# A change to a kernel

A Trainium2 kernel in raw Bass. Each change is traced through the code before it is run; then its result is given, and at the end why.

## The inputs

From the reference program:

~~~python
kernel_name = 'mk_gnn_resnorm_d1_gnn_r8_62d724'
~~~

The reference program's inputs, by name, type and shape:

~~~text
x: float32 [8192, 256]
src: int32 [131072]
dst: int32 [131072]
edge_attr_64: float32 [131072, 64]
L0_gnn_w_e: float32 [64, 256]
L0_gnn_b_e: float32 [256]
L0_gnn_w1: float32 [256, 256]
L0_gnn_b1: float32 [256]
L0_gnn_w2: float32 [256, 256]
L0_gnn_b2: float32 [256]
L0_gnn_bn1_g: float32 [256]
L0_gnn_bn1_b: float32 [256]
L0_gnn_in_w: float32 [768, 256]
L0_gnn_in_b: float32 [768]
L0_gnn_out_w: float32 [256, 256]
L0_gnn_out_b: float32 [256]
L0_gnn_bn2_g: float32 [256]
L0_gnn_bn2_b: float32 [256]
L0_gnn_m_w1: float32 [256, 512]
L0_gnn_m_b1: float32 [512]
L0_gnn_m_w2: float32 [512, 256]
L0_gnn_m_b2: float32 [256]
L0_gnn_bn3_g: float32 [256]
L0_gnn_bn3_b: float32 [256]
~~~

## The kernel

This version passes the check below. Parts that the changes do not touch are left out, as marked.

~~~python
from contextlib import ExitStack
import concourse.bass as bass
from concourse import mybir
fp32 = mybir.dt.float32
f32r = mybir.dt.float32r
i32 = mybir.dt.int32
ALU = mybir.AluOpType
ACT = mybir.ActivationFunctionType
AX = mybir.AxisListType
N, C, E, ED = 8192, 256, 131072, 64
H, NPG = 4, 32
DH = C // H
CC = C // 128
P = 128
TG = 8
GE = TG * P
NG = E // GE
PG = TG // 2
NP = NG * PG
IT = 32
GI = NG // IT
# ... lines 22 to 32 stand in the diff
NV = 30
NODE_STEPS = 20
# ... lines 35 to 40 stand in the diff
    pass
def gnn_layer(nc, t, out):
# ... lines 43 to 45 left out
    k.oT_dram = nc.dram_tensor("oT_dram", (IT, P, CC, NB), fp32, kind="Internal").ap()
    with ExitStack() as ctx:
        def sb(name, shape, dt=fp32):
            return ctx.enter_context(nc.sbuf_tensor(name, shape, dt))
        k.bank = [ctx.enter_context(nc.psum_tensor(f"bank{n}", [P, 512], fp32)) for n in range(8)]
        k.EA, k.G, k.X = k.bank[0:3], k.bank[3:5], k.bank[5:8]
        k.aggT = sb("aggT", [P, CC, N])
        k.ident, k.iota = sb("ident", [P, P]), sb("iota", [P, P])
        k.even, k.eps = sb("even", [P, 1]), sb("eps", [P, 1])
        k.vecT = sb("vecT", [P, NV])
        k.s12 = sb("s12", [P, 8])
        k.c0, k.c3, k.mb1 = sb("c0", [P, CC]), sb("c3", [P, CC]), sb("mb1", [P, 4])
        k.fold = sb("fold", [P, CC])
        k.base_i, k.bad_i = sb("base_i", [P, P], i32), sb("bad_i", [P, 1], i32)
# ... lines 60 to 90 stand in the diff
        k.rstd, k.fix = sb("rstd", [P, 2]), sb("fix", [P, 2])
        program(nc, k)
def program(nc, k):
    t, EA, G, X = k.t, k.EA, k.G, k.X
    aggT, ident, vecT, s12 = k.aggT, k.ident, k.vecT, k.s12
    xg, ea, mh, ml, onehot = k.xg, k.ea, k.mh, k.ml, k.onehot
    with ExitStack() as ctx:
        def sem(name):
# ... lines 99 to 109 stand in the diff
        s_ea = [sem(f"s_edge_attr_{n}") for n in range(NEA)]
        s_xg = [sem(f"s_gathered_{n}") for n in range(NX)]
        s_seed, s_prod, s_mh, s_ml = (sem(n) for n in ("s_x_seeded", "s_ea_product", "s_msg_high",
                                                       "s_msg_low"))
# ... lines 114 to 127 stand in the diff
        s_xn = [sem(f"s_x_rows_{n}") for n in range(2)]
# ... lines 129 to 135 stand in the diff
        out_blocks = k.out.rearrange("(i b p) c -> i p b c", b=2, p=P)
        @block.sync
        def _(sp):
            def load_ea(n):
                if n >= NEA:
# ... lines 141 to 150 stand in the diff
                sp.dma_start(aggT[:, :, i * NB:(i + 1) * NB],
                             t["xT"][i, :, :, :]).then_inc(s_pre[i % 2], 16)
            sp.dma_start(k.srcs[:, 0:8 * TG], t["srcs"][:, 0:8 * TG]).then_inc(s_src, 16)
            sp.dma_start(k.dst_g[:, :], t["dst_g"]).then_inc(s_dstg, 16)
            load_ea(0)
            sp.dma_start(k.dst_p[:, :, :], t["dst_p"]).then_inc(s_dstp, 16)
            sp.dma_start(k.srcs[:, 8 * TG:], t["srcs"][:, 8 * TG:]).then_inc(s_src2, 16)
# ... lines 158 to 161 left out
            for slot in range(SLOTS):
# ... lines 163 to 178 stand in the diff
                                     ).then_inc(s_xn[j % 2], 16)
                    if step == 19:
                        sp.wait_ge(s_y, j + 1)
                        sp.dma_start(out_blocks[j, :, :, :], k.y[:, j % 2, :, :]
                                     ).then_inc(s_out[j % 2], 16)
# ... lines 184 to 190 stand in the diff
                general_sync(nc, k, g, sp)
            stored()
        @block.gpsimd
        def _(pool):
            nc.gpsimd.memset(ident[:, :], 0.0).then_inc(s_ident, 1)
# ... lines 196 to 203 left out
            for q in range(NP):
# ... lines 205 to 208 left out
                if q >= NX:
                    pool.wait_ge(s_seed, q - NX + 1)
# ... lines 211 to 217 stand in the diff
                pool.wait_ge(s_go, 1)
                general_pool(nc, k, g, pool)
        @block.scalar
# ... lines 221 to 227 stand in the diff
            act.dma_start(k.owT[:, :, :], t["out_w"]).then_inc(s_ow, 16)
            act.dma_start(k.w1[:, :, :], t["w1"]).then_inc(s_w1, 16)
# ... lines 230 to 247 stand in the diff
                if n >= 1:
                    act.wait_ge(s_aggT, n)
                nc.scalar.copy(k.agg[:, :], G[n % 2][:, 0:C]).then_inc(s_agg, 1)
# ... lines 251 to 255 left out
            def attention(i, p):
                if p == 3:
                    act.wait_ge(s_q, i + 1)
                    if i >= 1:
                        act.wait_ge(s_sc, i)
                    biased(k.qT, X[1], vecT[:, V_INB:V_INB + 2], ACT.Identity).then_inc(s_qc, 1)
                if p == 7:
                    act.wait_ge(s_kk, i + 1)
                    biased(k.kT, X[0], vecT[:, V_INB + 2:V_INB + 4], ACT.Identity
                           ).then_inc(s_kc, 1)
                if p == 12:
                    act.wait_ge(s_v, i + 1)
                    if i >= 1:
                        act.wait_ge(s_av, i)
                    nc.scalar.copy(k.vn[:, :, :].rearrange("p b c -> p (b c)"), X[0][:, :]
                                   ).then_inc(s_vc, 1)
                if p == 10:
                    act.wait_ge(s_dif, i + 1)
                    nc.scalar.activation(k.ex[:, :, :], k.dif[:, :, :], ACT.Exp,
                                         scale=DH ** -0.5).then_inc(s_exp, 1)
                if p == 14:
                    act.wait_ge(s_av, i + 1)
# ... lines 278 to 289 stand in the diff
                if step == 1:
                    act.wait_ge(s_p1, j + 1)
                    if j >= 1:
                        act.wait_ge(s_p2, j)
                    biased(k.h1, A, vecT[:, V_B1:V_B1 + 2], ACT.Relu).then_inc(s_h1, 1)
                if step == 6:
                    act.wait_ge(s_o, j + 1)
                    if j >= 1:
                        act.wait_ge(s_p4, j)
                    else:
                        act.wait_ge(s_bias, 1)
                    for c in range(CC):
                        ins = nc.scalar.activation(k.z[:, c, :], k.o[:, c, :], ACT.Identity,
                                                   bias=k.c3[:, c:c + 1], scale=s12[:, 4 + c:5 + c])
                    ins.then_inc(s_z, 1)
                if step in (8, 10):
                    half = step // 2 - 4
                    act.wait_ge(s_p3, 2 * j + half + 1)
                    if j >= 1:
                        act.wait_ge(s_p4, j)
                    biased(k.h2[:, 2 * half:2 * half + 2, :], B,
                           k.mb1[:, 2 * half:2 * half + 2], ACT.Relu).then_inc(s_h2, 1)
                if step == 17:
                    act.wait_ge(s_mv, j + 1)
                    if j >= 1:
                        act.wait_ge(s_rs, 3 * j)
                    nc.scalar.activation(k.logv[:, :], k.mv[:, :, 1], ACT.Ln, bias=k.eps[:, 0:1]
                                         ).then_inc(s_log, 1)
                    act.wait_ge(s_log, j + 1)
                    nc.scalar.activation(k.root[:, :], k.logv[:, :], ACT.Exp, scale=-0.5
# ... lines 320 to 331 stand in the diff
                    attention(i, p)
                if 1 <= i <= IT:
                    attention(i - 1, p + PI)
                for j, step in nodes_in(slot):
                    node(j, step)
            with act.If(act.value_load(k.bad_i[0:1, 0:1], min_val=0, max_val=1) > 0):
                act.wait_ge(s_go, 1)
                general_scalar(nc, k, g, act)
        @block.vector
        def _(dve):
            made = [0]
            def step_of(ins):
                ins.then_inc(s_own, 1)
# ... lines 345 to 357 stand in the diff
            settle()
            step_of(nc.vector.tensor_scalar(base, lo, float(N - P), None, ALU.min))
            settle()
# ... lines 361 to 371 left out
            nc.vector.tensor_tensor(bad, bad, off, ALU.max).then_inc(s_base, 1)
            dve.wait_ge(s_baseT, 1)
            dve.wait_ge(s_dstp, 16)
            step_of(nc.vector.tensor_tensor(
                k.rel[:, :, :], k.dst_p[:, :, :],
# ... lines 377 to 392 stand in the diff
                    dve.wait_ge(s_ow, 16)
                    dve.wait_ge(s_w2, 16)
                    dve.wait_ge(s_m2, 16)
# ... lines 396 to 400 left out
                    ins.then_inc(s_scaled, 1)
# ... lines 402 to 432 left out
                if slot == 6:
                    dve.wait_ge(s_mc, 1)
                    nc.vector.tensor_tensor(k.mb1[:, :], X[2][:, 4:8], vecT[:, V_MB1:V_MB1 + 4],
# ... lines 436 to 442 stand in the diff
                if n >= 2:
                    dve.wait_ge(s_seg, 4 * (n - 1))
                nc.vector.tensor_tensor(
                    onehot[:, n % 2, :, :],
                    G[n % 2][:, 2 * P:3 * P].unsqueeze(1).to_broadcast([P, TG, P]),
                    k.rel[:, n, :].unsqueeze(2).to_broadcast([P, TG, P]),
                    ALU.is_equal).then_inc(s_hot, 1)
            def add_agg(n):
                at = nc.vector.value_load(k.base_i[0:1, n:n + 1], min_val=0, max_val=N - P)
                dve.wait_ge(s_aggT, n + 1)
                if n >= 1:
                    dve.wait_ge(s_added, n)
# ... lines 455 to 461 left out
            def attention(i, p):
                scores = [X[n][:, 0:H * NPG].rearrange("p (h n) -> p h n", n=NPG)
                          for n in (0, 2)]
                if p == 9:
                    dve.wait_ge(s_sc, i + 1)
                    for n in range(2):
                        ins = nc.vector.tensor_reduce(k.mx[:, H * n:H * n + H], scores[n],
                                                      AX.X, ALU.max)
                    ins.then_inc(s_soft, 1)
                    dve.wait_ge(s_soft, 4 * i + 1)
                    for n in range(2):
                        ins = nc.vector.tensor_tensor(
                            k.dif[:, H * n:H * n + H, :], scores[n],
                            k.mx[:, H * n:H * n + H].unsqueeze(2).to_broadcast([P, H, NPG]),
                            ALU.subtract)
                    ins.then_inc(s_dif, 1)
                if p == 11:
                    dve.wait_ge(s_exp, i + 1)
                    nc.vector.tensor_reduce(k.sm[:, :], k.ex[:, :, :], AX.X, ALU.add
                                            ).then_inc(s_soft, 1)
                    dve.wait_ge(s_soft, 4 * i + 2)
                    nc.vector.reciprocal(k.rs[:, :], k.sm[:, :]).then_inc(s_soft, 1)
                    dve.wait_ge(s_soft, 4 * i + 3)
                    nc.vector.tensor_tensor(k.prob[:, :, :], k.ex[:, :, :],
                                            k.rs[:, :].unsqueeze(2).to_broadcast([P, 2 * H, NPG]),
                                            ALU.mult).then_inc(s_soft, 1)
                    dve.wait_ge(s_soft, 4 * i + 4)
                    if i >= 1:
                        dve.wait_ge(s_av, i)
                    nc.vector.transpose(k.probT[:, :, :].rearrange("p h n -> p (h n)"),
                                        k.prob[:, :, :].rearrange("p h n -> p (h n)")
                                        ).then_inc(s_prob, 1)
            def node(j, step):
                A, B, D = X if j < IT - 1 else EA
                if step == 5:
                    dve.wait_ge(s_p2, j + 1)
# ... lines 498 to 506 stand in the diff
                    dve.wait_ge(s_p4, j + 1)
# ... lines 508 to 510 left out
                    nc.vector.tensor_tensor(k.r[:, :, :].rearrange("p b c -> p (b c)"), D[:, :],
                                            k.xn[:, j % 2, :, :].rearrange("p b c -> p (b c)"),
                                            ALU.add).then_inc(s_r, 1)
                if step == 16:
                    dve.wait_ge(s_r, j + 1)
# ... lines 516 to 522 left out
                if step == 18:
# ... lines 524 to 531 left out
                    nc.vector.scalar_tensor_tensor(k.rstd[:, :], k.fix[:, :], 1.5, k.root[:, :],
                                                   ALU.add, ALU.mult).then_inc(s_rs, 1)
# ... lines 534 to 536 left out
                    for b in range(2):
                        ins = nc.vector.tensor_scalar(k.y[:, j % 2, b, :], k.r[:, b, :],
                                                      k.mv[:, b, 0:1], k.rstd[:, b:b + 1],
                                                      ALU.subtract, ALU.mult)
# ... lines 541 to 548 stand in the diff
                        add_agg(n - 2)
                    if n < NG:
# ... lines 551 to 561 left out
        def _(pe):
# ... lines 563 to 572 left out
            ins.then_inc(s_set, 1)
            pe.wait_ge(s_base, 1)
            nc.tensor.transpose(X[0][:, 0:P], k.lohi[:, 2:3].to_broadcast([P, P]), ident[:, :])
# ... lines 576 to 613 stand in the diff
                ins.then_inc(s_aggT, 1)
            def weights(slot):
                if slot == 4:
                    pe.wait_ge(s_scaled, 1)
                    pe.wait_ge(s_vec, 16)
                    for b in range(CC):
                        ins = product(X[2][:, b:b + 1], CC,
                                      lambda c: k.owT[:, c, b * P:(b + 1) * P],
                                      lambda c: vecT[:, V_INB + 4 + c:V_INB + 5 + c])
                    ins.then_inc(s_fold, 1)
                if slot == 6:
                    pe.wait_ge(s_c0, 1)
                    pe.wait_ge(s_m1, 16)
                    for b in range(4):
                        ins = product(X[2][:, 4 + b:5 + b], CC,
                                      lambda c: k.m1[:, c, b * P:(b + 1) * P],
# ... lines 630 to 645 stand in the diff
                                  lambda c: k.iwT[:, c, o:o + P], lambda c: xT[:, c, :])
                    if b == 1:
                        ins.then_inc((s_q, s_kk)[n], 1)
                if p in (10, 11):
# ... lines 650 to 655 left out
                    if b == 1:
                        ins.then_inc(s_v, 1)
# ... lines 658 to 667 stand in the diff
                            col = (2 * b + c) * NPG
                            for n in range(4):
                                o = b * P + n * NPG
                                ins = nc.tensor.matmul(
                                    X[2 * (h % 2)][n * NPG:(n + 1) * NPG, col:col + NPG],
                                    k.qT[at:at + DH, c, o:o + NPG], k.kT[at:at + DH, c, o:o + NPG],
                                    start=True, stop=True)
                    ins.then_inc(s_sc, 1)
# ... lines 676 to 683 stand in the diff
                                r = slice(n * NPG, (n + 1) * NPG)
                                ins = nc.tensor.matmul(
                                    X[1][r, b * C + h * DH:b * C + (h + 1) * DH],
# ... lines 687 to 727 stand in the diff
                        ins.then_inc(s_p2, 1)
# ... lines 729 to 739 stand in the diff
                        ins = product(B[:, b * NB:(b + 1) * NB], CC,
                                      lambda c: k.m1[:, c, col:col + P], lambda c: k.o[:, c, :])
                    ins.then_inc(s_p3, 1)
# ... lines 743 to 749 stand in the diff
                    row = slice(b * P, (b + 1) * P)
                    to = D[:, b * C:(b + 1) * C]
                    product(to, 4, lambda c: k.h2[:, c, row], lambda c: k.m2[:, c, :], stop=False)
                    for c in range(CC):
                        ins = nc.tensor.matmul(to[:, c * P:(c + 1) * P], k.z[:, c, row],
# ... lines 755 to 776 stand in the diff
class General:
    TILES, BLOCKS = E // P, N // P
    def __init__(self, sem):
        self.init, self.load, self.x, self.rows, self.store = (sem(n) for n in (
            "s_init", "s_tile_loaded", "s_x_rows_g", "s_sum_rows", "s_rows_stored"))
        self.below, self.we, self.dst, self.T, self.featT, self.prod = (sem(n) for n in (
            "s_below", "s_we_g", "s_dst_cast", "s_tile_transposed", "s_featT", "s_product"))
        self.msg, self.sum, self.new, self.chain, self.free = (sem(n) for n in (
# ... lines 785 to 790 left out
        self.p3, self.h2, self.p4, self.norm, self.y, self.out = (sem(n) for n in (
            "s_g_m1", "s_g_h2", "s_g_m2", "s_g_norm", "s_g_y", "s_g_stored"))
        self.log, self.root = sem("s_g_log"), sem("s_g_root")
    @staticmethod
    def buffers(k):
        b = Kept()
        rows = k.xg
        b.rows_x, b.rows_s, b.msg = rows[:, 0, 0:C], rows[:, 0, C:2 * C], rows[:, 1, 0:C]
        b.block_rows, b.we = rows[:, 1, C:2 * C], rows[:, 2, 0:C]
        b.same, b.same_low = rows[:, 2, C:C + P], rows[:, 2, C + P:C + 2 * P]
        b.below, b.feat, b.featT = rows[:, 3, 0:P], rows[:, 3, P:P + ED], rows[:, 3, 2 * P:3 * P]
        b.dst_f, b.to_f, b.earlier = (rows[:, 4, n:n + 1] for n in range(3))
        b.src_i, b.dst_i, b.to_i = (k.dst_g[:, n:n + 1] for n in range(3))
        return b
def general_sync(nc, k, g, sp):
    b, t = General.buffers(k), k.t
    for n in range(4):
        sp.dma_start(k.sum_dram.rearrange("(n p r) c -> n p (r c)", n=4, p=P)[n, :, :],
                     t["x"].rearrange("(n p r) c -> n p (r c)", n=4, p=P)[n, :, :]
# ... lines 810 to 816 stand in the diff
            sp.dma_start(to, of[bass.ds(n * P, P)].rearrange("(p a) -> p a", a=1)
                         ).then_inc(g.load, 16)
        sp.dma_start(b.feat, t["edge_attr"][bass.ds(n * P, P), :]).then_inc(g.load, 16)
    sp.wait_ge(g.store, 16 * g.TILES)
    with sp.Fori(0, g.BLOCKS) as n:
        sp.wait_ge(g.placed, n + 1)
        sp.dma_start(b.block_rows, k.sum_dram[bass.ds(n * P, P), :]).then_inc(g.block, 16)
    x_blocks = t["x"].rearrange("(i b p) c -> i p b c", b=2, p=P)
# ... lines 825 to 833 stand in the diff
        sp.wait_ge(g.y, j + 1)
        sp.dma_start(out_blocks[bass.ds(j, 1), :, :, :].rearrange("a p b c -> (a p) b c"),
                     k.y[:, 0, :, :]).then_inc(g.out, 16)
    sp.wait_ge(g.out, 16 * IT + 16)
# ... lines 838 to 860 left out
    b, X = General.buffers(k), k.X
# ... lines 862 to 885 left out
def general_vector(nc, k, g, dve):
    b, X, bank = General.buffers(k), k.X, k.bank
# ... lines 888 to 891 left out
    with dve.Fori(0, g.TILES) as n:
# ... lines 893 to 915 left out
        nc.vector.tensor_tensor(b.rows_s, bank[3][:, 0:C], b.rows_s, ALU.add).then_inc(g.new, 1)
    dve.sem_inc(g.placed, 1)
# ... lines 918 to 922 left out
    dve.sem_inc(g.out, 16)
    with dve.Fori(0, IT) as j:
# ... lines 925 to 931 stand in the diff
# ... lines 932 to 936 left out
        dve.sem_inc(g.turn, 1)
# ... lines 938 to 960 left out
def general_tensor(nc, k, g, pe):
    b, X, bank, ident = General.buffers(k), k.X, k.bank, k.ident
# ... lines 963 to 986 left out
    with pe.Fori(0, IT) as j:
        pe.wait_ge(g.nl, 48 * j + 48)
        pe.sem_inc(g.turn, 1)
# ... lines 990 to 995 left out
        pe.sem_inc(g.turn, 1)
# ... lines 997 to 1003 stand in the diff
        pe.wait_ge(g.o, j + 1)
        pe.sem_inc(g.turn, 1)
# ... lines 1006 to 1009 left out
        pe.wait_ge(g.h2, j + 1)
# ... lines 1011 to 1020 left out
def kernel(**inputs):
# ... lines 1022 to 1025 left out
    def w(name):
        return np.asarray(inputs["L0_gnn_" + name])
    def by_row(a):
        return a.reshape(-1, P, a.shape[-1]).transpose(1, 0, 2)
    x, src, dst, ea = (np.asarray(inputs[n]) for n in ("x", "src", "dst", "edge_attr_64"))
    vectors = ("in_b", "b1", "b2", "bn1_g", "bn1_b", "out_b", "bn2_g", "bn2_b", "m_b1", "m_b2",
               "bn3_g", "bn3_b")
    laid = {
        "x": x, "src": src, "dst": dst, "edge_attr": ea,
        "xT": x.reshape(IT, NB, CC, P).transpose(0, 3, 2, 1),
        "srcs": src.reshape(NG * TG, P).T,
        "dst_g": dst.reshape(NG, GE),
# ... lines 1038 to 1044 stand in the diff
        "w1": by_row(w("w1")), "w2": by_row(w("w2")), "m1": by_row(w("m_w1")),
# ... lines 1046 to 1058 left out
~~~

## The check

Each version is built for the chip and then run in the instruction-level simulator with its race detector on. The run must end, and the outputs must be finite and agree with the reference within bounds. A version can fail by a data race, a semaphore race, a deadlock, NaN or inf, wrong values, a read of memory that it has not written, or a refusal by the build. The simulator fills memory that was never written with NaN and refuses most reads of bytes that still belong to an earlier tile.

## Change 1, to the kernel above

~~~diff
--- before.py
+++ after.py
@@ -22,11 +22,12 @@
 PI = GI * PG
 NB = N // IT
 NX = 8
-NEA = 3
+NEA = 4
 AHEAD = 3
 SLACK = 2
 BN_SCALE = 1.0 / (1.0 + 1e-5) ** 0.5
 LN_EPS = 1e-5
+BANK = [p % 3 for p in range(PI - 1)] + [1]
 PER = N // NG
 V_INB, V_B1, V_B2, V_G1, V_A1, V_OB, V_G2, V_A2, V_MB1, V_MB2, V_G3, V_A3 = (
     0, 6, 8, 10, 12, 14, 16, 18, 20, 24, 26, 28)
@@ -35,6 +36,10 @@
 LAST_START = 4 * (NG - 1) + 11
 NODE_START = [PI * (j + 2) for j in range(IT - 1)] + [LAST_START]
 SLOTS = LAST_START + NODE_STEPS
+def bank_of(q):
+    return BANK[q % PI]
+def last_in_bank(q):
+    return max((o for o in range(max(q - 4, 0), q) if bank_of(o) == bank_of(q)), default=None)
 def nodes_in(slot):
     return [(j, slot - at) for j, at in enumerate(NODE_START) if 0 <= slot - at < NODE_STEPS]
 class Kept:
@@ -60,31 +65,30 @@
         k.lohi = sb("lohi", [P, 6])
         k.srcs = sb("srcs", [P, NG * TG], i32)
         k.rel = sb("rel", [P, NG, TG])
-        k.dst_g, k.dst_p = sb("dst_g", [P, GE], i32), sb("dst_p", [P, NG, TG], i32)
         k.we = sb("we", [P, C])
-        k.be_raw = sb("be_raw", [2, 2, C])
-        k.be = sb("be", [2, 2, C], f32r)
-        k.ones = sb("ones", [2, P], f32r)
+        k.be_rows = sb("be_rows", [P, C])
         k.iwT, k.owT = sb("iwT", [P, CC, 3 * C]), sb("owT", [P, CC, C])
         k.w1, k.w2 = sb("w1", [P, CC, C]), sb("w2", [P, CC, C])
         k.m1, k.m2 = sb("m1", [P, CC, 2 * C]), sb("m2", [P, 4, C])
-        k.gammas = sb("gammas", [P, 3, C])
         k.xg = sb("xg", [P, NX, 2 * C])
         k.ea = sb("ea", [P, NEA, 4 * P])
         k.mh, k.ml = sb("mh", [P, 4, 2 * C], f32r), sb("ml", [P, 4, 2 * C], f32r)
         k.onehot = sb("onehot", [P, 2, TG, P], f32r)
         k.agg = sb("agg", [P, C])
-        k.xT = sb("xT", [P, 3, CC, NB])
+        k.xT, k.xo = sb("xT", [P, CC, NB]), sb("xo", [P, CC, NB])
         k.qT, k.kT = sb("qT", [P, CC, NB]), sb("kT", [P, CC, NB])
         k.vn = sb("vn", [P, 2, C])
         k.dif, k.ex = sb("dif", [P, 2 * H, NPG]), sb("ex", [P, 2 * H, NPG])
         k.prob, k.probT = sb("prob", [P, 2 * H, NPG]), sb("probT", [P, 2 * H, NPG])
         k.mx, k.sm, k.rs = sb("mx", [P, 2 * H]), sb("sm", [P, 2 * H]), sb("rs", [P, 2 * H])
         k.on = sb("on", [P, 2 * C])
-        k.oT = sb("oT", [P, 2, CC, NB])
+        k.oT = sb("oT", [P, CC, NB])
         k.h1, k.o, k.z = sb("h1", [P, CC, NB]), sb("o", [P, CC, NB]), sb("z", [P, CC, NB])
         k.h2 = sb("h2", [P, 4, NB])
         k.xn, k.y = sb("xn", [P, 2, 2, C]), sb("y", [P, 2, 2, C])
+        k.dst_g = k.h2[:, :, :].rearrange("p c n -> p (c n)").bitcast(i32)
+        k.dst_p = k.y[:, :, :, :].rearrange("p a b (g t) -> p (a b g) t", t=TG).bitcast(i32)
+        k.gammas = k.xn[:, :, :, :].rearrange("p a b c -> p (a b) c")[:, 0:3, :]
         k.r = sb("r", [P, 2, C])
         k.stats, k.mv = sb("stats", [P, 2, 6]), sb("mv", [P, 2, 2])
         k.logv, k.root = sb("logv", [P, 2]), sb("root", [P, 2])
@@ -99,11 +103,11 @@
             return ctx.enter_context(nc.semaphore(name))
         s_src, s_src2, s_dstg, s_dstp = (sem(f"s_{n}_loaded") for n in (
             "src", "src_rest", "dst_groups", "dst_tiles"))
-        s_we, s_be, s_vec, s_in, s_ow, s_w1, s_w2, s_m1, s_m2, s_gam = (
-            sem(f"s_{n}_loaded") for n in ("we", "be", "vectors", "in_w", "out_w", "w1", "w2",
+        s_we, s_ber, s_vec, s_in, s_ow, s_w1, s_w2, s_m1, s_m2, s_gam = (
+            sem(f"s_{n}_loaded") for n in ("we", "be_rows", "vectors", "in_w", "out_w", "w1", "w2",
                                            "m1", "m2", "gammas"))
         s_ident, s_set, s_own = sem("s_ident"), sem("s_banks_set"), sem("s_setup_chain")
-        s_base, s_baseT, s_beh = sem("s_base_made"), sem("s_base_spread"), sem("s_be_split")
+        s_base, s_baseT = sem("s_base_made"), sem("s_base_spread")
         s_scaled, s_fold, s_c0, s_mc = (sem(n) for n in ("s_weights_scaled", "s_v_bias_folded",
                                                          "s_c0_made", "s_m1_c0"))
         s_bias = sem("s_biases_made")
@@ -114,14 +118,14 @@
         s_hot, s_seg, s_agg, s_aggT, s_added = (sem(n) for n in (
             "s_onehot", "s_pair_summed", "s_agg_copied", "s_agg_transposed", "s_agg_added"))
         s_pre = [sem(f"s_agg_preloaded_{n}") for n in range(2)]
-        s_xT = [sem(f"s_xT_loaded_{n}") for n in range(3)]
+        s_xT, s_xo = sem("s_xT_loaded"), sem("s_xT_loaded_for_out")
         s_q, s_qc, s_kk, s_kc, s_v, s_vc = (sem(n) for n in (
             "s_q", "s_q_copied", "s_k", "s_k_copied", "s_v", "s_v_copied"))
         s_sc, s_dif, s_exp, s_prob, s_soft = (sem(n) for n in (
             "s_scores", "s_scores_shifted", "s_exp", "s_probs", "s_softmax_chain"))
         s_av, s_on, s_oT, s_oc = (sem(n) for n in ("s_o", "s_o_copied", "s_o_transposed",
                                                    "s_oT_copied"))
-        s_ost = [sem(f"s_oT_stored_{n}") for n in range(2)]
+        s_ost = sem("s_oT_stored")
         s_p1, s_h1, s_p2, s_o, s_z = (sem(n) for n in ("s_w1_product", "s_h1", "s_w2_product",
                                                        "s_out_made", "s_z"))
         s_p3, s_h2, s_p4 = sem("s_m1_product"), sem("s_h2"), sem("s_m2_product")
@@ -129,7 +133,7 @@
         s_r, s_st, s_mv, s_log, s_root, s_rs, s_y = (sem(n) for n in (
             "s_row", "s_stats", "s_variance", "s_log_variance", "s_root", "s_rstd_chain", "s_y"))
         s_out = [sem(f"s_out_stored_{n}") for n in range(2)]
-        s_go = sem("s_general_go")
+        s_go, s_turn = sem("s_general_go"), sem("s_product_turn")
         g = General(sem)
         block = ctx.enter_context(nc.Block())
         x_blocks = t["x"].rearrange("(i b p) c -> i p b c", b=2, p=P)
@@ -141,10 +145,13 @@
                     sp.wait_ge(s_prod, 2 * (n - NEA) + 2)
                 sp.dma_start(ea[:, n % NEA, :], t["ea"][n, :, :]).then_inc(s_ea[n % NEA], 16)
             def load_xT(i):
-                if i >= 3:
-                    sp.wait_ge(s_o, i - 2)
-                    sp.wait_ge(s_v, i - 2)
-                sp.dma_start(k.xT[:, i % 3, :, :], t["xT"][i, :, :, :]).then_inc(s_xT[i % 3], 16)
+                if i >= 1:
+                    sp.wait_ge(s_v, i)
+                sp.dma_start(k.xT[:, :, :], t["xT"][i, :, :, :]).then_inc(s_xT, 16)
+            def load_xo(j):
+                if j >= 1:
+                    sp.wait_ge(s_o, j)
+                sp.dma_start(k.xo[:, :, :], t["xT"][j, :, :, :]).then_inc(s_xo, 16)
             def preload(i):
                 if i >= 2:
                     sp.wait_ge(s_pre[i % 2], 16 * (i // 2))
@@ -163,16 +170,18 @@
                 i, p = slot // PI, slot % PI
                 if slot % PG == 2 and slot // PG + 2 < NG:
                     load_ea(slot // PG + 2)
-                if p == 3 and 1 <= i <= IT:
+                if p == 8 and 1 <= i <= IT:
+                    load_xo(i - 1)
                     sp.wait_ge(s_oc, i)
-                    sp.dma_start(k.oT_dram[i - 1, :, :, :], k.oT[:, (i - 1) % 2, :, :]
-                                 ).then_inc(s_ost[(i - 1) % 2], 16)
+                    sp.dma_start(k.oT_dram[i - 1, :, :, :], k.oT[:, :, :]).then_inc(s_ost, 16)
                 if p == 6 and i + AHEAD < IT:
                     preload(i + AHEAD)
                 if p == 12 and i + 1 < IT:
                     load_xT(i + 1)
                 for j, step in nodes_in(slot):
                     if step == 5:
+                        if j == 0:
+                            sp.wait_ge(s_scaled, 1)
                         if j >= 2:
                             sp.wait_ge(s_r, j - 1)
                         sp.dma_start(k.xn[:, j % 2, :, :], x_blocks[j, :, :, :]
@@ -184,7 +193,7 @@
             def stored():
                 for n in range(2):
                     sp.wait_ge(s_out[n], 16 * (IT // 2))
-                    sp.wait_ge(s_ost[n], 16 * (IT // 2))
+                sp.wait_ge(s_ost, 16 * IT)
             with sp.If(sp.value_load(k.bad_i[0:1, 0:1], min_val=0, max_val=1) > 0):
                 stored()
                 sp.sem_inc(s_go, 1)
@@ -211,7 +220,8 @@
                 for n in range(2):
                     at = 2 * q + n
                     pool.indirect_dma_start(
-                        xg[:, q % NX, n * C:(n + 1) * C], None, t["x"],
+                        xg[:, q % NX, n * C:(n + 1) * C], None,
+                        t["x"],
                         bass.IndirectOffsetOnAxis(k.srcs[:, at:at + 1], 0)
                     ).then_inc(s_xg[q % NX], 16)
             with pool.If(pool.value_load(k.bad_i[0:1, 0:1], min_val=0, max_val=1) > 0):
@@ -221,7 +231,7 @@
         def _(act):
             nc.scalar.preload_act_table_set("natural_log_exp_and_others")
             act.dma_start(k.we[:, :], t["we"]).then_inc(s_we, 16)
-            act.dma_start(k.be_raw[:, :, :], t["be"]).then_inc(s_be, 16)
+            act.dma_start(k.be_rows[:, :], t["be_rows"]).then_inc(s_ber, 16)
             act.dma_start(vecT[:, :], t["vec"]).then_inc(s_vec, 16)
             act.dma_start(k.iwT[:, :, :], t["in_w"]).then_inc(s_in, 16)
             act.dma_start(k.gammas[:, :, :], t["gammas"]).then_inc(s_gam, 16)
@@ -230,18 +240,11 @@
             act.dma_start(k.w2[:, :, :], t["w2"]).then_inc(s_w2, 16)
             act.dma_start(k.m1[:, :, :], t["m1"]).then_inc(s_m1, 16)
             act.dma_start(k.m2[:, :, :], t["m2"]).then_inc(s_m2, 16)
-            def seed(q):
-                act.wait_ge(s_xg[q % NX], 32 * (q // NX + 1))
-                if q >= 3:
-                    act.wait_ge(s_ml, q - 2)
-                else:
-                    act.wait_ge(s_set, 1)
-                nc.scalar.copy(EA[q % 3][:, :], xg[:, q % NX, :]).then_inc(s_seed, 1)
             def high(q):
                 act.wait_ge(s_prod, q // 2 + 1)
                 if q >= 4:
                     act.wait_ge(s_seg, q - 3)
-                nc.scalar.activation(mh[:, q % 4, :], EA[q % 3][:, :], ACT.Relu
+                nc.scalar.activation(mh[:, q % 4, :], EA[bank_of(q)][:, :], ACT.Relu
                                      ).then_inc(s_mh, 1)
             def copy_agg(n):
                 act.wait_ge(s_seg, 4 * n + 4)
@@ -278,12 +281,12 @@
                     if i >= 1:
                         act.wait_ge(s_oT, i)
                     nc.scalar.copy(k.on[:, :], X[1][:, :]).then_inc(s_on, 1)
-                if p == PI:
+                if p == PI + 5:
                     act.wait_ge(s_oT, i + 1)
-                    if i >= 2:
-                        act.wait_ge(s_p2, i - 1)
-                        act.wait_ge(s_ost[i % 2], 16 * (i // 2))
-                    nc.scalar.copy(k.oT[:, i % 2, :, :].rearrange("p c n -> p (c n)"), X[1][:, :]
+                    if i >= 1:
+                        act.wait_ge(s_p2, i)
+                        act.wait_ge(s_ost, 16 * i)
+                    nc.scalar.copy(k.oT[:, :, :].rearrange("p c n -> p (c n)"), X[1][:, :]
                                    ).then_inc(s_oc, 1)
             def node(j, step):
                 A, B, D = X if j < IT - 1 else EA
@@ -320,12 +323,8 @@
                                          ).then_inc(s_root, 1)
             for slot in range(SLOTS):
                 i, p = slot // PI, slot % PI
-                if slot % 2 == 0 and slot < NP:
-                    seed(slot)
                 if 2 <= slot < NP + 2:
                     high(slot - 2)
-                if slot % 2 == 1 and slot < NP:
-                    seed(slot)
                 if slot % PG == 3 and 1 <= slot // PG <= NG:
                     copy_agg(slot // PG - 1)
                 if i < IT:
@@ -345,13 +344,27 @@
                 made[0] += 1
             def settle():
                 dve.wait_ge(s_own, made[0])
+            def seed(q):
+                dve.wait_ge(s_xg[q % NX], 32 * (q // NX + 1))
+                if last_in_bank(q) is None:
+                    dve.wait_ge(s_set, 1)
+                else:
+                    dve.wait_ge(s_ml, last_in_bank(q) + 1)
+                nc.vector.tensor_tensor(
+                    EA[bank_of(q)][:, :].rearrange("p (t c) -> p t c", c=C),
+                    k.be_rows[:, :].unsqueeze(1).to_broadcast([P, 2, C]),
+                    xg[:, q % NX, :].rearrange("p (t c) -> p t c", c=C), ALU.add
+                ).then_inc(s_seed, 1)
             lo, hi, base, bad, span, off = (k.lohi[:, n:n + 1] for n in range(6))
             dve.wait_ge(s_ident, 4)
             for n in range(2):
                 ins = nc.vector.tensor_copy(G[n][:, 2 * P:3 * P], k.iota[:, :])
             step_of(ins)
-            nc.vector.tensor_scalar(k.ones[:, :], ident[0:2, :], 0.0, 1.0, ALU.mult, ALU.add)
             nc.vector.memset(k.eps[:, :], LN_EPS)
+            dve.wait_ge(s_ber, 16)
+            dve.wait_ge(s_ber, 16)
+            seed(0)
+            seed(1)
             dve.wait_ge(s_dstg, 16)
             nc.vector.tensor_reduce(hi, k.dst_g[:, :], AX.X, ALU.max)
             step_of(nc.vector.tensor_reduce(lo, k.dst_g[:, :], AX.X, ALU.min))
@@ -377,16 +390,8 @@
                 X[0][:, 0:P].unsqueeze(2).to_broadcast([P, NG, TG]), ALU.subtract))
             nc.vector.tensor_copy(k.base_i[:, :], X[0][:, 0:P])
             step_of(nc.vector.tensor_reduce(span, X[0][:, P:2 * P], AX.X, ALU.max))
-            dve.wait_ge(s_be, 16)
-            step_of(nc.vector.tensor_copy(k.be[:, :, :], k.be_raw[:, :, :]))
             settle()
             nc.vector.tensor_copy(k.bad_i[:, :], span)
-            step_of(nc.vector.tensor_tensor(k.be_raw[:, :, :], k.be_raw[:, :, :],
-                                            k.be[:, :, :].bitcast(fp32), ALU.subtract))
-            settle()
-            nc.vector.scalar_tensor_tensor(k.be[:, :, :], k.be[:, :, :].bitcast(fp32),
-                                           ident[0:2, 0:1], k.be_raw[:, :, :], ALU.mult, ALU.add
-                                           ).then_inc(s_beh, 1)
             def weights(slot):
                 if slot == 3:
                     dve.wait_ge(s_gam, 16)
@@ -436,7 +441,7 @@
                                             ALU.add).then_inc(s_bias, 1)
             def low(q):
                 dve.wait_ge(s_mh, q + 1)
-                nc.vector.scalar_tensor_tensor(ml[:, q % 4, :], EA[q % 3][:, :], 0.0,
+                nc.vector.scalar_tensor_tensor(ml[:, q % 4, :], EA[bank_of(q)][:, :], 0.0,
                                                mh[:, q % 4, :].bitcast(fp32), ALU.max,
                                                ALU.subtract).then_inc(s_ml, 1)
             def make_onehot(n):
@@ -498,9 +503,10 @@
                     if j >= 1:
                         dve.wait_ge(s_p3, 2 * j)
                         dve.wait_ge(s_z, j)
+                    dve.wait_ge(s_xo, 16 * (j + 1))
                     for c in range(CC):
                         ins = nc.vector.scalar_tensor_tensor(
-                            k.o[:, c, :], k.xT[:, j % 3, c, :], s12[:, 6 + c:7 + c],
+                            k.o[:, c, :], k.xo[:, c, :], s12[:, 6 + c:7 + c],
                             D[:, c * NB:(c + 1) * NB], ALU.mult, ALU.add)
                     ins.then_inc(s_o, 1)
                 if step == 15:
@@ -541,8 +547,12 @@
                     ins.then_inc(s_y, 1)
             for slot in range(SLOTS):
                 i, p = slot // PI, slot % PI
+                if slot % 2 == 0 and 2 <= slot < NP:
+                    seed(slot)
                 if 2 <= slot < NP + 2:
                     low(slot - 2)
+                if slot % 2 == 1 and 2 <= slot < NP:
+                    seed(slot)
                 if slot % PG == 1:
                     n = slot // PG
                     if 2 <= n < NG + 2:
@@ -576,38 +586,36 @@
             nc.tensor.transpose(X[0][:, P:2 * P], k.lohi[:, 3:4].to_broadcast([P, P]), ident[:, :]
                                 ).then_inc(s_baseT, 1)
             pe.wait_ge(s_we, 16)
-            pe.wait_ge(s_beh, 1)
-            def products(d):
-                n, h = d // 2, d % 2
+            def since(i, first):
+                return i >= first if isinstance(i, int) else True
+            def products(i, at):
+                n, h = at // PG, at % PG // 2
                 if h == 0:
-                    pe.wait_ge(s_ea[n % NEA], 16 * (n // NEA + 1))
-                pe.wait_ge(s_seed, 2 * d + 2)
+                    pe.wait_ge(s_ea[n], 16 * (i + 1))
+                pe.wait_ge(s_seed, PI * i + at + 2)
+                pe.sem_inc(s_turn, 1)
                 for two in range(2):
                     for pair in range(2):
                         rows = slice(pair * ED, (pair + 1) * ED)
-                        at = (2 * h + two) * P
-                        nc.tensor.matmul(EA[(2 * d + pair) % 3][:, two * C:(two + 1) * C],
-                                         ea[rows, n % NEA, at:at + P], k.we[rows, :],
-                                         start=False, stop=False, skip_group_check=True)
-                for pair in range(2):
-                    ins = nc.tensor.matmul(EA[(2 * d + pair) % 3][:, :], k.ones[:, :],
-                                           k.be[:, :, :].rearrange("p b c -> p (b c)"),
-                                           start=False, stop=True, skip_group_check=True)
+                        tile = (2 * h + two) * P
+                        ins = nc.tensor.matmul(EA[BANK[at + pair]][:, two * C:(two + 1) * C],
+                                               ea[rows, n, tile:tile + P], k.we[rows, :],
+                                               start=False, stop=True, skip_group_check=True)
                 ins.then_inc(s_prod, 1)
-            def sum_pair(q):
-                n, j = q // PG, q % PG
+            def sum_pair(i, at):
+                n, j = at // PG, at % PG
                 if j == 0:
-                    pe.wait_ge(s_hot, n + 1)
-                pe.wait_ge(s_ml, q + 1)
+                    pe.wait_ge(s_hot, GI * i + n + 1)
+                pe.wait_ge(s_ml, PI * i + at + 1)
                 for two in range(2):
                     for half in (mh, ml):
                         ins = nc.tensor.matmul(G[n % 2][:, 0:C], onehot[:, n % 2, 2 * j + two, :],
-                                               half[:, q % 4, two * C:(two + 1) * C],
+                                               half[:, at % 4, two * C:(two + 1) * C],
                                                start=j == 0 and two == 0 and half is mh,
                                                stop=j == PG - 1 and two == 1 and half is ml)
                 ins.then_inc(s_seg, 1)
-            def transpose_agg(n):
-                pe.wait_ge(s_agg, n + 1)
+            def transpose_agg(i, n):
+                pe.wait_ge(s_agg, GI * i + n + 1)
                 for c in range(CC):
                     ins = nc.tensor.transpose(G[n % 2][:, c * P:(c + 1) * P],
                                               k.agg[:, c * P:(c + 1) * P], ident[:, :])
@@ -630,16 +638,16 @@
                                       lambda c: k.c0[:, c:c + 1])
                     ins.then_inc(s_mc, 1)
             def attention(i, p):
-                xT = k.xT[:, i % 3, :, :]
+                xT = k.xT
                 if p in (1, 2, 5, 6):
                     n, b = p // 4, (p - 1) % 2
                     if p == 1:
-                        pe.wait_ge(s_xT[i % 3], 16 * (i // 3 + 1))
-                        if i == 0:
+                        pe.wait_ge(s_xT, 16 * (i + 1))
+                        if not since(i, 1):
                             pe.wait_ge(s_in, 16)
                         else:
-                            pe.wait_ge(s_oc, i)
-                    if p == 5 and i >= 2:
+                            pe.wait_ge(s_on, i)
+                    if p == 5 and since(i, 2):
                         pe.wait_ge(s_h1, i - 1)
                     o = n * C + b * P
                     ins = product((X[1], X[0])[n][:, b * NB:(b + 1) * NB], CC,
@@ -658,10 +666,11 @@
                 if p == 8:
                     pe.wait_ge(s_qc, i + 1)
                     pe.wait_ge(s_kc, i + 1)
-                    if i == 0:
+                    if not since(i, 1):
                         pe.wait_ge(s_bias, 1)
-                    if i >= 2:
+                    if since(i, 2):
                         pe.wait_ge(s_o, i - 1)
+                    pe.sem_inc(s_turn, 1)
                     for b in range(2):
                         for h in range(H):
                             at, c = DH * (h % 2), h // 2
@@ -676,8 +685,9 @@
                 if p == 13:
                     pe.wait_ge(s_prob, i + 1)
                     pe.wait_ge(s_vc, i + 1)
-                    if i >= 2:
+                    if since(i, 2):
                         pe.wait_ge(s_h2, 2 * (i - 1))
+                    pe.sem_inc(s_turn, 1)
                     for b in range(2):
                         for h in range(H):
                             for n in range(4):
@@ -687,41 +697,44 @@
                                     k.probT[r, H * (h % 2) + 2 * b + h // 2, :],
                                     k.vn[r, b, h * DH:(h + 1) * DH], start=True, stop=True)
                     ins.then_inc(s_av, 1)
-                if p == 15:
-                    pe.wait_ge(s_on, i + 1)
+                if p == PI + 4:
+                    if isinstance(i, int) and i == IT - 1:
+                        pe.wait_ge(s_on, i + 1)
+                    else:
+                        pe.wait_ge(s_qc, i + 2)
                     for c in range(CC):
                         for b in range(2):
                             ins = nc.tensor.transpose(
                                 X[1][:, c * NB + b * P:c * NB + (b + 1) * P],
                                 k.on[:, b * C + c * P:b * C + (c + 1) * P], ident[:, :])
                     ins.then_inc(s_oT, 1)
-            def node(j, step):
-                A, B, D = X if j < IT - 1 else EA
+            def node(j, step, last=False):
+                A, B, D = EA if last else X
                 if step == 0:
-                    pe.wait_ge(s_added, min(GI * (j + 1) + SLACK, NG))
-                    if j == 0:
+                    pe.wait_ge(s_added, NG if last else GI * (j + 1) + SLACK)
+                    if not since(j, 1):
                         pe.wait_ge(s_w1, 16)
-                    if j < IT - 1:
+                    if last:
+                        pe.wait_ge(s_ml, NP)
+                    elif not isinstance(j, int) or j + 2 < IT + 1:
                         pe.wait_ge(s_vc, j + 2)
-                    else:
-                        pe.wait_ge(s_ml, NP)
                     for b in range(CC):
                         ins = product(A[:, b * NB:(b + 1) * NB], CC,
                                       lambda c: k.w1[:, c, b * P:(b + 1) * P],
-                                      lambda c: aggT[:, c, j * NB:(j + 1) * NB])
+                                      lambda c: aggT[:, c, bass.ds(j * NB, NB)])
                     ins.then_inc(s_p1, 1)
                 if step in (3, 4):
                     b = step - 3
                     if b == 0:
                         pe.wait_ge(s_oc, j + 1)
                         pe.wait_ge(s_h1, j + 1)
-                        if 1 <= j < IT - 1:
-                            pe.wait_ge(s_r, j)
-                        if j < IT - 1:
+                        if not last:
+                            if since(j, 1):
+                                pe.wait_ge(s_r, j)
                             pe.wait_ge(s_dif, j + 2)
                     to = D[:, b * NB:(b + 1) * NB]
                     product(to, CC, lambda c: k.owT[:, c, b * P:(b + 1) * P],
-                            lambda c: k.oT[:, j % 2, c, :], stop=False)
+                            lambda c: k.oT[:, c, :], stop=False)
                     ins = product(to, CC, lambda c: k.w2[:, c, b * P:(b + 1) * P],
                                   lambda c: k.h1[:, c, :], start=False)
                     if b == 1:
@@ -729,11 +742,9 @@
                 if step in (7, 9):
                     half = step // 2 - 3
                     pe.wait_ge(s_o, j + 1)
-                    if half == 0 and j + 2 < IT:
-                        pe.wait_ge(s_qc, j + 3)
-                    elif half == 0:
-                        pe.wait_ge(s_oc, IT)
-                    if half == 1:
+                    if half == 0:
+                        pe.wait_ge(s_oc, IT if last else j + 2)
+                    else:
                         pe.wait_ge(s_h2, 2 * j + 1)
                     for b in range(2):
                         col = (2 * half + b) * P
@@ -743,7 +754,7 @@
                 if step in (12, 14):
                     b = step // 2 - 6
                     if b == 0:
-                        if j + 2 < IT:
+                        if not isinstance(j, int) or j + 2 < IT:
                             pe.wait_ge(s_dif, j + 3)
                         pe.wait_ge(s_h2, 2 * j + 2)
                         pe.wait_ge(s_z, j + 1)
@@ -755,22 +766,33 @@
                                                ident[:, :], start=False, stop=c == CC - 1)
                     if b == 1:
                         ins.then_inc(s_p4, 1)
-            for slot in range(SLOTS):
-                i, p = slot // PI, slot % PI
-                if 3 <= slot < NP + 3:
-                    sum_pair(slot - 3)
-                if slot % PG == 0 and 2 <= slot // PG < NG + 2:
-                    transpose_agg(slot // PG - 2)
-                if i == 0:
-                    weights(slot)
-                if i < IT:
-                    attention(i, p)
-                if 1 <= i <= IT:
-                    attention(i - 1, p + PI)
-                for j, step in nodes_in(slot):
-                    node(j, step)
-                if slot % 2 == 1 and slot < NP:
-                    products(slot // 2)
+            def iteration(i):
+                first = isinstance(i, int) and i == 0
+                after = isinstance(i, int) and i == IT
+                for p in range(PI):
+                    if (p >= 3 or not first) and (p < 3 or not after):
+                        sum_pair(i, p - 3)
+                    if p % PG == 0 and (p // PG >= 2 or not first) and (p // PG < 2 or not after):
+                        transpose_agg(i, p // PG - 2)
+                    if first:
+                        weights(p)
+                    if not after:
+                        attention(i, p)
+                    if not first:
+                        attention(i - 1, p + PI)
+                    if since(i, 2):
+                        node(i - 2, p)
+                    if after and p >= LAST_START - PI * IT:
+                        node(IT - 1, p - (LAST_START - PI * IT), True)
+                    if p % 2 == 1 and not after:
+                        products(i, p - 1)
+            for i in range(3):
+                iteration(i)
+            with pe.Fori(3, IT) as i:
+                iteration(i)
+            iteration(IT)
+            for step in range(PI * (IT + 1) - LAST_START, NODE_STEPS):
+                node(IT - 1, step, True)
             with pe.If(pe.value_load(k.bad_i[0:1, 0:1], min_val=0, max_val=1) > 0):
                 pe.wait_ge(s_go, 1)
                 general_tensor(nc, k, g, pe)
@@ -810,7 +832,7 @@
                      ).then_inc(g.init, 16)
     sp.wait_ge(g.wl, 1)
     sp.dma_start(b.we[0:ED, :], t["we"][0:ED, :]).then_inc(g.we, 16)
-    sp.dma_start(b.we[ED:ED + 1, :], t["be"][0:1, 0, :]).then_inc(g.we, 16)
+    sp.dma_start(b.we[ED:ED + 1, :], t["be_rows"][0:1, :]).then_inc(g.we, 16)
     with sp.Fori(0, g.TILES) as n:
         sp.wait_ge(g.free, n + 1)
         for to, of in ((b.src_i, t["src"]), (b.dst_i, t["dst"])):
@@ -825,9 +847,9 @@
     out_blocks = k.out.rearrange("(i b p) c -> i p b c", b=2, p=P)
     with sp.Fori(0, IT) as j:
         sp.wait_ge(g.out, 16 * j + 16)
-        sp.dma_start(k.xT[:, 0, :, :], t["xT"][bass.ds(j, 1), :, :, :].rearrange(
+        sp.dma_start(k.xT[:, :, :], t["xT"][bass.ds(j, 1), :, :, :].rearrange(
             "a p c n -> (a p) c n")).then_inc(g.nl, 16)
-        sp.dma_start(k.oT[:, 0, :, :], k.oT_dram[bass.ds(j, 1), :, :, :].rearrange(
+        sp.dma_start(k.oT[:, :, :], k.oT_dram[bass.ds(j, 1), :, :, :].rearrange(
             "a p c n -> (a p) c n")).then_inc(g.nl, 16)
         sp.dma_start(k.xn[:, 0, :, :], x_blocks[bass.ds(j, 1), :, :, :].rearrange(
             "a p b c -> (a p) b c")).then_inc(g.nl, 16)
@@ -925,7 +947,7 @@
         dve.wait_ge(g.p2, j + 1)
         dve.sem_inc(g.turn, 1)
         for c in range(CC):
-            ins = nc.vector.scalar_tensor_tensor(k.o[:, c, :], k.xT[:, 0, c, :],
+            ins = nc.vector.scalar_tensor_tensor(k.o[:, c, :], k.xT[:, c, :],
                                                  k.s12[:, 6 + c:7 + c],
                                                  X[1][:, c * NB:(c + 1) * NB], ALU.mult, ALU.add)
         ins.then_inc(g.o, 1)
@@ -997,7 +1019,7 @@
         for n in range(CC):
             to = X[1][:, n * NB:(n + 1) * NB]
             product(to, CC, lambda c: k.owT[:, c, n * P:(n + 1) * P],
-                    lambda c: k.oT[:, 0, c, :], stop=False)
+                    lambda c: k.oT[:, c, :], stop=False)
             ins = product(to, CC, lambda c: k.w2[:, c, n * P:(n + 1) * P],
                           lambda c: k.h1[:, c, :], start=False)
         ins.then_inc(g.p2, 1)
@@ -1038,7 +1060,7 @@
         "dst_p": dst.reshape(NG, TG, P).transpose(2, 0, 1),
         "ea": ea.reshape(NG, 2, 2, 2, P, ED).transpose(0, 2, 5, 1, 3, 4).reshape(NG, P, 4 * P),
         "we": np.concatenate([w("w_e"), w("w_e")]),
-        "be": np.broadcast_to(w("b_e"), (2, 2, C)),
+        "be_rows": np.broadcast_to(w("b_e"), (P, C)),
         "vec": np.concatenate([w(n).reshape(-1, P) for n in vectors]).T,
         "gammas": np.broadcast_to(np.stack([w("bn1_g"), w("bn2_g"), w("bn3_g")]), (P, 3, C)),
         "in_w": by_row(w("in_w").T), "out_w": by_row(w("out_w").T),
~~~

### Trace

1. Hunks in order.
   - Constants: NEA 3→4, new `BANK`, `bank_of`, `last_in_bank`.
   - Buffers: `dst_g`, `dst_p`, `gammas` become views of `h2`, `y`, `xn`. `be_raw`, `be`, `ones` go and `be_rows` comes. `xT` and `oT` become single, and `xo` is new.
   - Semaphores: `s_ber`, one `s_xT`, `s_xo`, one `s_ost`, `s_turn`; `s_beh` goes.
   - sync: `load_xT`, `load_xo`, the oT store moved to p 8, a wait on `s_scaled`.
   - gpsimd: a line break only. scalar: `seed` removed, the oT copy moved to p = PI+5.
   - vector: `seed` added, the be split removed, `xo` read in step 5.
   - tensor: bias matmuls removed, transposes moved to PI+4, the slot loop turned into `iteration(i)` with `pe.Fori(3, IT)`.
   - General path: shapes follow. Host: `be_rows`.

2. Space. Removed per partition: dst_g 4096, dst_p 4096, be_raw 2048, be 2048, ones 512, gammas 3072, oT 2048, xT 4096. Added: be_rows 1024, ea 2048, xo 2048. The total shrinks.

3. Views. `h2` has 4·256 = 1024 words = GE. `y` has 2·2·256 = 1024 words, viewed as 128 by 8. Rows 0 to 2 of the four in `xn` hold gammas.
   - Could xn be loaded before gammas are read? sync at step 5, j = 0, has `sp.wait_ge(s_scaled, 1)`, and j = 1 follows on the same queue. The multiplications fall before `ins.then_inc(s_scaled, 1)` in vector order, though their lines are left out.
   - `h2` is first written by scalar at node 0 step 8, after `s_p3`, which needs `s_o` from vector, long after its reduces of `dst_g`. `y` is written by vector itself at step 18, after `settle()` covered `rel`. Both close.

4. Banks of seeds. BANK is 0,1,2,…,0,1,2 for p 0..14, then 1. q = 3 gives last 0, wait `s_ml` ≥ 1. q = 15 (bank 1) looks in 11..14, finds 13, waits 14. q = 16 (bank 0) finds 12, waits 13. q = 17 (bank 1) finds 15, waits 16. q = 18 (bank 2) finds 14, waits 15. Each is the true previous user of the bank, so its product, high and low reads are over.

5. Can vector wait on its own later `low`? Slot q even seeds before `low(q-2)`, so lows to q-3 are issued; even q needs at most q-3 (q = 16 needs 12, q = 18 needs 14). Odd q runs `low(q-2)` first, and q = 15 and 17 need exactly q-2. low(15) needs high(15), which needs `s_prod` 8 from tensor slot 15, which needs seeds 14 and 15. No cycle.

6. Seed instruction. The inputs are be_rows with a zero step and xg, both SBUF from partition 0; the output is fp32 in PSUM. The Trainium skill (PSUM) says vector writes leave `has_written` alone and a matmul without `first_mm` adds where the bit is set. The setting matmuls end with `s_set`; their lines are left out, but seeds 0, 1 and 2 wait for it (`last_in_bank` is None) and bank bits stay set, since products use `start=False`. Each half of a bank gets one matmul per pair, and the bias is now in the seed. The two row tiles (rows 0 and 64) go to different banks: (0,1), (2,0), …, (2,1) for p 14 and 15.

7. Removing `pe.wait_ge(s_beh, 1)`: did it protect X[0], which vector reads for `rel`, `base_i` and `span`? The next tensor write of X[0] is k at slot 5 of i = 0, with no wait of its own. At slot 4 `weights` waits `s_scaled`, raised by vector in its slot 3, after the `settle()` on the span reduce; slot 3's `sum_pair` also waits `s_ml` and `s_hot`. Of the X banks, slot 1 writes X[1] only. Ordered. `bad_i` now has no increment of its own; gpsimd reads it after `s_seed` 504, and vector's strict FIFO puts those seeds after the copy. The others read it after later vector increments too.

8. Early seeds 0 and 1 stand before the base work. They need `s_ber`, the gathers (which for q < 8 wait no seed) and `s_set`, raised before tensor's `pe.wait_ge(s_base, 1)`. No cycle is visible. The doubled `s_ber` wait is harmless.

9. Single buffers. load_xT(i) waits `s_v` ≥ i, the last read of tile i-1 (p 11). load_xo(j) waits `s_o` ≥ j; vector waits `s_xo` ≥ 16(j+1). Node 0 step 5 is slot 37, its load slot 24; j = 31 loads at slot 520 and is used at 524, and `s_o` 31 comes from slot 517. Each semaphore has one DMA in flight, because the next load depends on the reader that waited.
   - oT(i) is written by scalar at slot 16(i+1)+5 after `s_p2` ≥ i (node i-1 step 4, slot 16(i+1)+4) and `s_ost` ≥ 16i. The store of i follows `s_oc` ≥ i+1. `stored()` asks 16·32 = 512, the full sum.

10. Bank X[1] over one iteration i: q at p 1, 2 waits `s_on` ≥ i; qc at p 3; transpose of i-1 at p 4 waits `s_qc` ≥ i+1; oc at p 5; node m1 at p 7 waits `s_oc` ≥ j+2 = i; av at p 13 waits `s_h2` ≥ 2(i-1).
   - At i = 1 the h2 wait is absent; does av(1) meet the oc(0) read? It waits `s_vc` ≥ 2, raised by scalar at slot 28 after its slot 21 copy, in FIFO order. Closed.
   - The transpose reads `k.on`, covered by `s_on` ≥ i at p 1; for tile 31 the code waits `s_on` 32 directly.

11. X[2] and X[0]. Node steps 3, 4 wait `s_r` ≥ j and `s_dif` ≥ j+2; scores at p 8 wait `s_o` ≥ i-1 and `s_kc`; step 12 waits `s_dif` ≥ j+3. k at p 5 waits `s_h1` ≥ i-1. Node step 0 waits `s_vc` ≥ j+2. j = 30: `s_vc` 32, `s_added` 126, both reachable. The v waits at p 10 are left out and unchanged.

12. Tensor rewrite. sum_pair(i, p-3) for p = 0: at = -3, n = -1, j = 1, bank G[1], wait 16i-2, as q = 16i-3 gave. transpose_agg with p//4-2 = -2: wait 4i-1. Guards drop q < 0 at i = 0 and q ≥ 512 at i = 32. products: n = at//4, and with NEA = 4 group 4i+n uses `s_ea[n]`, count 16(i+1). Negative `at % 4` matches q % 4.
   - Nodes: i = 2..32 gives j = 0..30, steps 0..15; tensor has none above 14. The last starts at p = 519-512 = 7, steps 0..8, then range(528-519, 20) = 9..19. Its banks are EA after `s_ml` 512.
   - In the Fori, Python tests on i go through `since` or `isinstance`; the trip range 3..31 needs all the waits that `since` turns on. `bass.ds(j * NB, NB)` with j 1..29 is within 8192. `s_turn` is never waited on.

13. Cross-engine cycle check at i: scalar p 5 needs tensor p 4 (transpose, node step 4); tensor p 4 needs scalar p 3; tensor p 7 needs scalar p 5 and vector p 5, which needs tensor p 4 and the xo load from the iteration before. sync p 8 needs scalar p 5 and vector p 5. Each of these edges points back in slots.

14. General path: `be_rows[0:1, :]` is 1 by 256, as the old row; `dst_g` columns lie in h2, used there only before its node loop; xT and oT shapes match their DMAs.

15. Weighing: no fault found. The riskiest new access is the write of the single `oT` while node i-1 and the store may still read it, closed by `act.wait_ge(s_p2, i)` and `act.wait_ge(s_ost, 16 * i)`; next is the X[1] transpose, closed by `pe.wait_ge(s_qc, i + 2)`. What remains is the builder's handling of many register-valued waits in the loop, which no printed line settles. A pass is forecast.

Verdict before the run: it passes the check (chance of passing: 82 in 100).

### Result

The version passed the check. It also gave the right result on a Trainium2 chip.

## Why change 1 passed

A near version failed with a data race:

~~~text
PsumBankConflict: PSUM bank conflict (core 0): PE WRITE(bank3) and the earlier DVE READ(bank3) both use PSUM bank 3, partitions 0-31, and nothing orders them: the earlier instruction is DVE instruction #25 and engine PE is only synchronized with DVE instructions through #23.
Prior Instruction I-7713 : DVE TensorTensor wait:S[s_msg_low]>=1 out=[dt.float32@bank0_set:[[512, 128], [1, 512]]] in=[dt.float32@bank3_set+256:[[512, 128], [0, 2], [1, 256]], dt.float32@xg_set+1536:[[4096, 128], [1, 512]]] op=AluOpType.add  update:S[s_x_seeded]++1
[cut]
~~~

From that version to this one:

~~~diff
--- before.py
+++ after.py
@@ -108,5 +108,5 @@
                                            "m1", "m2", "gammas"))
         s_ident, s_set, s_own = sem("s_ident"), sem("s_banks_set"), sem("s_setup_chain")
-        s_base, s_baseT, s_kept = sem("s_base_made"), sem("s_base_spread"), sem("s_be_in_bank")
+        s_base, s_baseT = sem("s_base_made"), sem("s_base_spread")
         s_scaled, s_fold, s_c0, s_mc = (sem(n) for n in ("s_weights_scaled", "s_v_bias_folded",
                                                          "s_c0_made", "s_m1_c0"))
@@ -353,14 +353,15 @@
                 nc.vector.tensor_tensor(
                     EA[bank_of(q)][:, :].rearrange("p (t c) -> p t c", c=C),
-                    G[0][:, C:2 * C].unsqueeze(1).to_broadcast([P, 2, C]),
+                    k.be_rows[:, :].unsqueeze(1).to_broadcast([P, 2, C]),
                     xg[:, q % NX, :].rearrange("p (t c) -> p t c", c=C), ALU.add
                 ).then_inc(s_seed, 1)
             lo, hi, base, bad, span, off = (k.lohi[:, n:n + 1] for n in range(6))
             dve.wait_ge(s_ident, 4)
-            step_of(nc.vector.tensor_copy(G[1][:, 2 * P:3 * P], k.iota[:, :]))
+            for n in range(2):
+                ins = nc.vector.tensor_copy(G[n][:, 2 * P:3 * P], k.iota[:, :])
+            step_of(ins)
             nc.vector.memset(k.eps[:, :], LN_EPS)
             dve.wait_ge(s_ber, 16)
-            nc.vector.tensor_copy(G[0][:, C:2 * C], k.be_rows[:, :]).then_inc(s_kept, 1)
-            dve.wait_ge(s_kept, 1)
+            dve.wait_ge(s_ber, 16)
             seed(0)
             seed(1)
@@ -449,5 +450,5 @@
                 nc.vector.tensor_tensor(
                     onehot[:, n % 2, :, :],
-                    G[1][:, 2 * P:3 * P].unsqueeze(1).to_broadcast([P, TG, P]),
+                    G[n % 2][:, 2 * P:3 * P].unsqueeze(1).to_broadcast([P, TG, P]),
                     k.rel[:, n, :].unsqueeze(2).to_broadcast([P, TG, P]),
                     ALU.is_equal).then_inc(s_hot, 1)
~~~

The easiest place to break was the seed, which moved from the scalar engine to the vector engine and gained a second operand. It holds because that operand is `k.be_rows[:, :]`, in SBUF. The only PSUM bank a seed touches is its own EA bank, ordered by `dve.wait_ge(s_ml, last_in_bank(q) + 1)` before the seed (by `dve.wait_ge(s_set, 1)` for seeds 0 to 2, which have no earlier pair in the bank) and by the products' `s_seed` wait after it.

The near version kept the bias in `G[0][:, C:2 * C]`, so every seed also read bank 3. The message's prior instruction waits `S[s_msg_low]>=1`, reads `bank3_set+256` and reads `xg_set+1536`. Since 1536 = 3·512, it is seed(3). The unnamed tensor write is likely `sum_pair` for pair 0 into `G[0][:, 0:C]`. It waits `s_ml` ≥ 1 and `s_hot` ≥ 1, and neither covers seed(3), which vector issues after low(0) and low(1). The message confirms this: PE is synchronized through DVE #23, and the read is #25.

The columns are disjoint, but the message objects to the same bank and partitions. The Trainium skill on PSUM gives the same rule, by bank and 32-partition quadrant. The near version on a chip: not run.

The trace in hindsight. The forecast was right. Step 6 decided it: it puts both seed inputs in SBUF. Step 4 orders the EA banks, with waits 14, 13, 16 and 15 for q = 15 to 18, which recount correctly. Step 6 rested on left-out lines for the matmuls that set the bank bits, steps 8 and 11 on left-out waits for the gathers and for v, and step 14 on unseen general-path lines. The simulator run settles the doubt about register-valued waits in `pe.Fori(3, IT)` for that run, and the chip run gave the right result too. Neither shows whether the general path was taken. The trace did not say that seeds must stay off the G banks.

To carry over. When an operand is moved into or out of a PSUM bank, check each read of it against every other engine's read or write of that bank and quadrant, disjoint columns included, and find the wait that covers that exact read.
